# Reordering the Vector engine's tail: last expert-tile evacuations and the sums for the later output chunks

A Trainium2 kernel in raw Bass, reviewed for correctness before it was run.

## The reference

~~~python
import numpy as np
import jax
import jax.numpy as jnp
def _softmax(x, axis=-1):
    return jax.nn.softmax(x, axis=axis)
def _gelu(x):
    return jax.nn.gelu(x, approximate=True)
def _silu(x):
    return jax.nn.silu(x)
def _sigmoid(x):
    return jax.nn.sigmoid(x)
def _layernorm(x, axis=-1, eps=1e-05):
    m = jnp.mean(x, axis=axis, keepdims=True)
    v = jnp.var(x, axis=axis, keepdims=True)
    return (x - m) / jnp.sqrt(v + eps)
def _scatter_add(tgt, idx, src, axis=0):
    return tgt.at[idx].add(src)
def _segment_sum(src, seg, n):
    return jax.ops.segment_sum(src, seg, n)
kernel_name = 'mk_seq_preln_d1_jaxref_r8_c82277'
def setup_inputs(seed: int=0):
    np.random.seed(seed)
    _w = jnp.asarray
    def _L0_attn_setup():
        import jax, jax.numpy as jnp
        import numpy as np
        D_ATT_IN = 128
        NUM_HEADS = 16
        D_Q = 64
        D_V = 64
        D_MODEL = 128
        def _trunc_normal(key, shape, std):
            return jax.random.truncated_normal(key, -3.0, 3.0, shape, dtype=jnp.float32) * std
        key = jax.random.key(seed)
        k_x, k_q, k_k, k_v, k_o = jax.random.split(key, 5)
        def init_w(k, out_f, in_f):
            s = np.sqrt(2.0 / (in_f + out_f))
            return _trunc_normal(k, (out_f, in_f), s)
        return {'in_features': jax.random.normal(k_x, (4, 256, D_ATT_IN), dtype=jnp.float32), 'w_q': init_w(k_q, NUM_HEADS * D_Q, D_ATT_IN), 'w_k': init_w(k_k, NUM_HEADS * D_Q, D_ATT_IN), 'w_v': init_w(k_v, NUM_HEADS * D_V, D_ATT_IN), 'w_o': init_w(k_o, D_MODEL, NUM_HEADS * D_V)}
    _L0_attn_in = _L0_attn_setup()
    def _L0_ffn_setup():
        import jax, jax.numpy as jnp
        import numpy as np
        E, K, D, H = (8, 2, 128, 256)
        B, S = (1, 128)
        def _grouped_swiglu(x_sorted, counts, w1, w2, w3):
            if hasattr(jax.lax, 'ragged_dot'):
                gs = counts.astype(jnp.int32)
                h = jax.nn.silu(jax.lax.ragged_dot(x_sorted, w1, gs)) * jax.lax.ragged_dot(x_sorted, w3, gs)
                return jax.lax.ragged_dot(h, w2, gs)
            pos = jnp.arange(x_sorted.shape[0])
            eid = jnp.searchsorted(jnp.cumsum(counts), pos, side='right')
            out = jnp.zeros((x_sorted.shape[0], w2.shape[-1]), x_sorted.dtype)
            for e in range(w1.shape[0]):
                xm = jnp.where((eid == e)[:, None], x_sorted, 0.0)
                he = jax.nn.silu(xm @ w1[e]) * (xm @ w3[e])
                out = out + he @ w2[e]
            return out
        key = jax.random.key(seed)
        k0, k1, k2, k3, k4 = jax.random.split(key, 5)
        sD = 1.0 / np.sqrt(D)
        sH = 1.0 / np.sqrt(H)
        return {'hidden_states': jax.random.normal(k0, (B, S, D), jnp.float32), 'gate_w': jax.random.normal(k1, (E, D), jnp.float32) * sD, 'w1': jax.random.normal(k2, (E, D, H), jnp.float32) * sD, 'w2': jax.random.normal(k3, (E, H, D), jnp.float32) * sH, 'w3': jax.random.normal(k4, (E, D, H), jnp.float32) * sD}
    _L0_ffn_in = _L0_ffn_setup()
    _d = {'L0_attn_in_features': _L0_attn_in['in_features'], 'L0_attn_w_q': _L0_attn_in['w_q'], 'L0_attn_w_k': _L0_attn_in['w_k'], 'L0_attn_w_v': _L0_attn_in['w_v'], 'L0_attn_w_o': _L0_attn_in['w_o'], 'L0_ffn_gate_w': _L0_ffn_in['gate_w'], 'L0_ffn_w1': _L0_ffn_in['w1'], 'L0_ffn_w2': _L0_ffn_in['w2'], 'L0_ffn_w3': _L0_ffn_in['w3']}
    _x0 = _d['L0_attn_in_features']
    _d['L0_attn_in_features'] = jax.random.normal(jax.random.fold_in(jax.random.key(seed), 1), (4, 1024, 128), dtype=_x0.dtype)
    del _x0
    return _d
def reference(L0_attn_in_features, L0_attn_w_q, L0_attn_w_k, L0_attn_w_v, L0_attn_w_o, L0_ffn_gate_w, L0_ffn_w1, L0_ffn_w2, L0_ffn_w3):
    def _L0_attn_ref(in_features, w_q, w_k, w_v, w_o):
        import jax, jax.numpy as jnp
        import numpy as np
        D_ATT_IN = 128
        NUM_HEADS = 16
        D_Q = 64
        D_V = 64
        D_MODEL = 128
        def _trunc_normal(key, shape, std):
            return jax.random.truncated_normal(key, -3.0, 3.0, shape, dtype=jnp.float32) * std
        q = jnp.einsum('oi,bsi->bso', w_q, in_features)
        k = jnp.einsum('oi,bsi->bso', w_k, in_features)
        v = jnp.einsum('oi,bsi->bso', w_v, in_features)
        s = in_features.shape[-2]
        scores = jnp.einsum('bqd,bkd->bqk', q, k) / jnp.sqrt(jnp.asarray(k.shape[-1], q.dtype))
        causal = jnp.tril(jnp.ones((s, s), dtype=bool))
        scores = jnp.where(causal[None, :, :], scores, -jnp.inf)
        att = jax.nn.softmax(scores, axis=-1)
        ctx = jnp.einsum('bqk,bkd->bqd', att, v)
        return jnp.einsum('oi,bsi->bso', w_o, ctx)
    def _L0_ffn_ref(hidden_states, gate_w, w1, w2, w3):
        import jax, jax.numpy as jnp
        import numpy as np
        E, K, D, H = (8, 2, 128, 256)
        B, S = (1, 128)
        def _grouped_swiglu(x_sorted, counts, w1, w2, w3):
            if hasattr(jax.lax, 'ragged_dot'):
                gs = counts.astype(jnp.int32)
                h = jax.nn.silu(jax.lax.ragged_dot(x_sorted, w1, gs)) * jax.lax.ragged_dot(x_sorted, w3, gs)
                return jax.lax.ragged_dot(h, w2, gs)
            pos = jnp.arange(x_sorted.shape[0])
            eid = jnp.searchsorted(jnp.cumsum(counts), pos, side='right')
            out = jnp.zeros((x_sorted.shape[0], w2.shape[-1]), x_sorted.dtype)
            for e in range(w1.shape[0]):
                xm = jnp.where((eid == e)[:, None], x_sorted, 0.0)
                he = jax.nn.silu(xm @ w1[e]) * (xm @ w3[e])
                out = out + he @ w2[e]
            return out
        x = hidden_states.reshape(-1, D)
        N = x.shape[0]
        scores = jax.nn.softmax(x @ gate_w.T, axis=-1)
        top_scores, sel = jax.lax.top_k(scores, K)
        sel_flat = sel.T.reshape(-1)
        scores_flat = top_scores.T.reshape(-1)
        order = jnp.argsort(sel_flat, stable=True)
        tok_sorted = order % N
        scores_sorted = scores_flat[order]
        counts = jnp.bincount(sel_flat, length=E)
        x_sorted = x[tok_sorted]
        y = _grouped_swiglu(x_sorted, counts, w1, w2, w3)
        weighted = y * scores_sorted[:, None]
        out = jnp.zeros((N, D), x.dtype).at[tok_sorted].add(weighted)
        return out.reshape(hidden_states.shape)
    x = L0_attn_in_features
    x = x + _L0_attn_ref(_layernorm(x, axis=-1), L0_attn_w_q, L0_attn_w_k, L0_attn_w_v, L0_attn_w_o)
    x = x + _L0_ffn_ref(_layernorm(x, axis=-1), L0_ffn_gate_w, L0_ffn_w1, L0_ffn_w2, L0_ffn_w3)
    return x
_drawn_inputs = setup_inputs
def setup_inputs(seed=0):
    import zlib
    import numpy as np
    out = dict(_drawn_inputs(seed))
    spreads = {}
    factors = {}
    for name, (base, spread) in spreads.items():
        noise = np.random.default_rng([zlib.crc32(name.encode()), seed]).standard_normal(out[name].shape)
        drawn = base * np.exp(spread * noise) if base else spread * noise
        out[name] = jnp.asarray(drawn.astype(out[name].dtype))
    for name, factor in factors.items():
        out[name] = (out[name] * factor).astype(out[name].dtype)
    return out
~~~

## The kernel before

This version passed the check below.

Parts that the change does not touch are left out, as marked.

~~~python
from contextlib import ExitStack
import numpy as np
import concourse.bass as bass
from concourse import mybir
P = 128
B, S, D = 4, 1024, 128
E, H, K = 8, 256, 2
F_ATT = 1024
EPS = 1e-5
N_TOK = B * S
QT = S // P
N_TILES = B * QT
HALF_QT = QT // 2
ORDER = list(range(HALF_QT))
for _b in range(B):
    for _i in range(HALF_QT):
        late = [_b * QT + HALF_QT + _i]
        early = [(_b + 1) * QT + _i] if _b + 1 < B else []
        ORDER += late + early
assert sorted(ORDER) == list(range(N_TILES))
FC = F_ATT // P
GROUPS = [(a, 4) for a in range(0, N_TILES, 4)]
MOST = max(n for _, n in GROUPS)
NG = len(GROUPS)
ROWS_RING = 16
DMAS = (4, 5)
GROUPS_OF = {a + n: gr for gr, (a, n) in enumerate(GROUPS) for n in range(GROUPS[gr][1])}
ROW = D + 4
VG = D + E
COL_DEST, COL_W = D, D + 1
STRETCH = N_TOK + P
LANES = 8
OUT_LANES = 2 * LANES
MOST_TILES = (K * N_TOK + E * (P - 1)) // P
NT = MOST_TILES
LISTED = -(-NT // LANES) * LANES
SPARE = LISTED - K * N_TOK // P
HALF = 4
ROWS_HALF = K * P * sum(n for _, n in GROUPS[:HALF + 1])
NT0 = (ROWS_HALF - E * (P - 1)) // P // LANES * LANES
NEAR = 16
FAR, LATER = 6, 63
SOWN = 3
LEVELS = (HALF, FAR, len(GROUPS) - 1, len(GROUPS) - 1)
SEG = len(LEVELS) * E
# ... lines 46 to 49 left out
N_PARTS = 5
REST_AT = [8, 9, 10, 12, 14, 16, 18]
M0 = NT0 // LANES
XS_ROWS = E * STRETCH + SPARE * P
YB_ROWS = K * N_TOK + (E + SPARE) * P
MASK = -3.0e38
IN_RANGE = "counts add up to K * N_TOK, and the expert number of a list entry is clamped to E - 1"
WIDE = H // P * D
SET = 2 * H
LIST0 = 4
RING, AHEAD = 4, 3
LEAD, LAG = 4, 3
FIN = 4
SOW_LAG = 5
STORED = (K * P * (N_TILES - SOWN) + E * (P - 1)) // P
BY_PE = NT - STORED
NF = N_TILES // FIN
ZF = 3
CHUNKS = [(0, 2), (4, 4), (6, 4), (12, 4), (14, 4), (20, 4), (22, 4), (28, 2)]
N_EARLY, N_LATER = 5, 7
FETCH_AT = [66, 67, 68, 69, 70]
ADD_AT = [59, 61, 62, 64, 65]
REST_OF = (STORED // OUT_LANES, STORED % OUT_LANES)
# ... lines 73 to 76 left out
XT_LEAD, TV_LEAD, S_LEAD = 3, 2, 1
STAT1_GROUP, STAT1_EARLY = 4, 12
WARM, WARM_ON = 5, 8
NORM1_LEAD, NORM1_BY_DVE = 4, 8
PV_LAG, X1_LAG, NORM2_LAG = 1, 2, 3
ROUTE_LAG, RANK_LAG, WEIGH_LAG = 2, 3, 4
def build(nc, x, w_q, w_k, w_v, w_o, gate_w, w1, w2, w3, out):
    f32, bf16 = mybir.dt.float32, mybir.dt.bfloat16
    i32, u32 = mybir.dt.int32, mybir.dt.uint32
    ALU, ACT, AX = mybir.AluOpType, mybir.ActivationFunctionType, mybir.AxisListType
    ds = bass.ds
    xs = nc.dram_tensor("expert_rows", (XS_ROWS, ROW), f32, kind="Internal").ap()
    yb = nc.dram_tensor("choice_rows", (YB_ROWS, D), f32, kind="Internal").ap()
    ctx = ExitStack()
    with ctx:
        def sb(name, shape, dt=f32):
            return ctx.enter_context(nc.sbuf_tensor(name, shape, dt))
        def pb(name):
            return ctx.enter_context(nc.psum_tensor(name, [P, 512], f32))
        def sem(name):
            return ctx.enter_context(nc.semaphore(name))
        three = sb("three", [P, K + 1, N_TILES, VG])
        X = three[:, 0, :, :]
        done = sb("done", [P, N_EARLY, FIN, D])
        W = sb("W", [P, E * SET])
        We = W[:, :].rearrange("p (e c) -> p e c", e=E)
# ... lines 103 to 117 left out
        XX = sb("XX", [P, N_TILES, P])
        TL = three[:, 1:, :, :].rearrange("p k t c -> p (k t c)")[:, 0:N_TILES * (P + VG)].rearrange(
# ... lines 120 to 125 left out
        PT = sb("PT", [P, 2, S])
        woT = PT[:, 0, 0:FC * P].rearrange("p (c q) -> p c q", c=FC)
        MT = PT[:, 1, 0:P]
# ... lines 129 to 142 left out
        NL = len(LEVELS)
# ... lines 144 to 163 left out
        pS = [ctx.enter_context(nc.psum_tensor(f"scores{i}", [P, 1024], f32)) for i in range(2)]
# ... lines 165 to 196 left out
        sum2, last0, last1 = sem("sum2"), sem("last0"), sem("last1")
        assert NF - N_EARLY == LAG
        yf_in = [sem(f"yf_in{c}") for c in range(NF)]
        sum0, sum1, out_done = sem("sum0"), sem("sum1"), sem("out_done")
        N_DESTS = 2 + (NF - 2) // 2
        N_CONST, N_PADS, M_TILES = 6, 12 + K * N_DESTS, LISTED // LANES
# ... lines 203 to 230 left out
        RANKS = pM[:, 0:(MOST + 2) * E]
        LAST_SLOT = N_TILES - 1 + LANES
        LAST_WIDE = N_TILES - HALF_QT
        assert RANK_LAG <= LANES
        assert BY_PE <= len(pick) and STORED // OUT_LANES == (NT - 1) // OUT_LANES
        LAST = NF - 1
        yv = yb[0:K * N_TOK, :].rearrange("(k c p i) d -> p k c i d", k=K, c=NF, i=FIN)
# ... lines 238 to 241 left out
        PAIR = [0, 1, 7, 0, 1, 7, 6, 0]
        LAST_TURN = NT - LEAD
        ACC = [bank[7], bank[6]]
# ... lines 245 to 250 left out
        def pair_before(t):
            return next((n for n in range(t - 1, -1, -1) if pair_bank(n) == pair_bank(t)), None)
        assert pair_bank(LAST_TURN - 1) == 6 and pair_bank(LAST_TURN - 2) == 7 and STORED >= LAST_TURN - LAG
        assert all(pair_before(t) == t - RING for t in range(LANES, LAST_TURN + 1))
        def stores_in(eng, t0, t1):
# ... lines 256 to 258 left out
        def fetch_last(eng, k):
            eng.dma_start(yf[:, LAST - N_EARLY, k, :, :], yv[:, k, LAST, :, :]).then_inc(yf_in[LAST], 16)
        def write_last(eng, h):
            n, z = pieces(LAST)[h]
            eng.wait_ge(last1, h + 1)
            eng.dma_start(ov[:, n:n + z, :], X[:, n:n + z, 0:D]).then_inc(out_done, 16)
        block = ctx.enter_context(nc.Block())
        @block.sync
        def _(sp):
# ... lines 268 to 290 left out
            for k in range(K):
                sp.dma_start(yv[:, k, LAST, :, :], padrows[:, 0:FIN, 0:D]).then_inc(y_zero, 16)
            def load(m, pads=(), between=False):
                _, firsts = nc.values_load_multi_w_load_instructions(
                    row0[0:1, ds(m * LANES, LANES)], engines=[sp.engine], min_val=0, max_val=XS_ROWS - P,
                    skip_runtime_bounds_check_because=IN_RANGE)
                for j, r in enumerate(firsts):
                    if isinstance(m, int) and m * LANES + j >= NT:
                        break
                    if not isinstance(m, int) or m >= 1:
# ... lines 301 to 322 left out
            def fetch(c):
                for k in range(K):
                    if c < N_EARLY:
                        for n, z in pieces(c):
                            i = 0 if n == CHUNKS[c][0] else 2
                            sp.dma_start(three[:, 1 + k, n:n + z, 0:D], yv[:, k, c, i:i + z, :]).then_inc(yf_in[c], 16)
                    else:
                        sp.dma_start(yf[:, c - N_EARLY, k, :, :], yv[:, k, c, :, :]).then_inc(yf_in[c], 16)
            def write(c):
                sp.wait_ge(sum0, c + 1)
# ... lines 333 to 344 left out
            for m in range(FETCH_AT[0] // LANES, M_TILES):
                load(m, between=True)
            for c in range(N_EARLY):
                write(c)
            stores_in(sp, 0, LATER)
            for c in range(N_EARLY, LAST):
                fetch(c)
            stores_in(sp, LATER, STORED)
# ... lines 353 to 356 left out
        def _(pool):
# ... lines 358 to 386 left out
            def routing_constants():
                for k in range(K):
                    D_ = dests[:, :, k].bitcast(u32)
# ... lines 390 to 400 left out
                for to in (stretch0[:, :], stretchb[:, 0, :]):
                    nc.gpsimd.iota(to, [[STRETCH, E]], base=0, channel_multiplier=0,
                                   allow_small_or_imprecise_dtypes=True).then_inc(pads_rdy, 1)
                nc.gpsimd.iota(place_of_tok[:, :, :], [[1, SOWN], [FIN, P]], base=LAST * FIN * P + FIN - SOWN, channel_multiplier=0,
                               allow_small_or_imprecise_dtypes=True).then_inc(pads_rdy, 1)
                nc.gpsimd.iota(iotat[:, :], [[1, LISTED]], base=0, channel_multiplier=0,
# ... lines 407 to 419 left out
            def store(r, q):
                pool.wait_ge(y_rdy, r * OUT_LANES + q + 1)
                if not isinstance(r, int):
                    pool.sem_inc(held, 1)
                    pool.wait_ge(step_mm, r * OUT_LANES + q + 2 + LAG)
                    pool.sem_inc(held, 1)
                nc.gpsimd.indirect_dma_start(
# ... lines 427 to 481 left out
        def _(pe):
# ... lines 483 to 523 left out
            def ranks(gr):
# ... lines 525 to 530 left out
                R_ = RANKS[:, 0:n * E].rearrange("p (a e) -> p a e", a=n)
# ... lines 532 to 611 left out
            def pair(m, j, w):
# ... lines 613 to 615 left out
                if static and used is None:
                    pe.wait_ge(*((xT_rdy, 2 * t + 2) if t < 2 else (x1_rdy, N_TILES - 1) if b is pO else (place_rdy, NG)))
                elif static and used < LAG:
                    pe.wait_ge(xT_rdy, used + LEAD + 1)
                else:
                    pe.wait_ge(y_rdy, used - LAG + 1)
                if not static or t < LAST_TURN:
                    n = (j + LEAD) % LANES
                    pe.wait_ge(xt_in[n], 16 * (m + (j + LEAD) // LANES + 1))
                    i = nc.tensor.transpose(b[:, 0:P], xt[:, n, 0:D], identf[:, :])
                if not static or t >= LAG:
                    pe.wait_ge(g_rdy, t - LAG + 1)
                    for c in range(H // P):
                        i = mm(b[:, P:P + D], g[:, (j - LAG) % RING, c * P:(c + 1) * P], w2_sb[:, ds(w + c * D, D)],
                               start=c == 0, stop=c == H // P - 1)
                i.then_inc(step_mm, 1)
# ... lines 632 to 636 left out
            def step(m, j, w):
# ... lines 638 to 640 left out
                if m_is_0 and has_xx(N_TILES + j):
                    transposes(N_TILES + j)
                pair(m, j, w[LIST0 + j - LAG])
                if static and t >= STORED + SOW_LAG:
                    sow(t - SOW_LAG)
# ... lines 646 to 684 left out
            w = weights_of(M_TILES - 1)
            for j in range(NT - (M_TILES - 1) * LANES):
                step(M_TILES - 1, j, w)
            for t in range(NT - LAG, NT):
                pair(*divmod(t + LAG, LANES), w[LIST0 + t % LANES])
                if t - 2 >= STORED:
                    sow(t - 2)
            sow(NT - 2)
            sow(NT - 1)
        @block.scalar
        def _(act):
# ... lines 696 to 736 left out
            for s in range(-XT_LEAD, LAST_SLOT + 1):
# ... lines 738 to 745 left out
                if s >= N_TILES:
                    stage(*divmod(s - N_TILES + AHEAD, LANES), w[s - N_TILES + AHEAD])
                    silu(0, s - N_TILES)
                if s == -XT_LEAD:
# ... lines 750 to 784 left out
            w = weights_of(M_TILES - 1, LANES - AHEAD)
            last = NT - (M_TILES - 1) * LANES
            for j in range(last):
                if j + AHEAD < last:
# ... lines 789 to 791 left out
            fetch_last(act, 1)
            for c in range(N_EARLY, N_LATER):
                act.wait_ge(sum1, c + 1)
                for n, z in pieces(c):
# ... lines 796 to 798 left out
        def _(dve):
# ... lines 800 to 981 left out
                elif part == 3:
                    jumps(NT1, segments, base)
                elif part == 4:
                    experts_of(t, segments)
                elif part == 5:
                    jumped(t, segments)
                else:
                    for n in range(1, NL):
                        link(v.scalar_tensor_tensor(
                            out=e_of[:, t], in0=past[:, :].rearrange("p (t e) -> p t e", e=SEG)[:, :, n * E - 1],
                            scalar=float(-E), in1=e_of[:, t], op0=ALU.mult, op1=ALU.add))
                    places_of(t, base)
            def out_head(h):
                dve.wait_ge(head_mm, h + 1)
                v.tensor_copy(xT[:, 2 * h:2 * h + 2, :],
                              bank[h][:, 0:2 * P].rearrange("p (n c) -> p n c", n=2)).then_inc(xT_rdy, 2)
            def keep_places(r, q):
                if not isinstance(r, int) or r >= 1:
                    dve.wait_ge(y_out[q], 16 * r)
                v.tensor_copy(ycol[:, q, :], xt[:, q % LANES, COL_DEST:COL_W + 1]).then_inc(ycol_rdy, 1)
            def out_pair(r, q):
                t = r * OUT_LANES + q
                b = bank[pair_bank(t if isinstance(r, int) else OUT_LANES + q % RING)]
                dve.wait_ge(step_mm, t + 1)
                if not isinstance(r, int) or t < LAST_TURN:
                    v.tensor_copy(xT[:, (q + LEAD) % RING, :], b[:, 0:P]).then_inc(xT_rdy, 1)
                    keep_places(r + (q + LEAD) // OUT_LANES, (q + LEAD) % OUT_LANES)
                if not isinstance(r, int) or t >= LAG:
                    n = (q - LAG) % OUT_LANES
                    v.tensor_scalar(ysb[:, n, :], b[:, P:P + D], ycol[:, n, 1:2], None, ALU.mult).then_inc(y_rdy, 1)
            def gated(m, j):
                dve.wait_ge(sil_rdy, m * LANES + j + 1)
                v.tensor_tensor(g[:, j % RING, :], sil[:, j % RING, :], bank[2 + j % RING][:, H:2 * H],
                                ALU.mult).then_inc(g_rdy, 1)
            def low_places():
                q = STORED % OUT_LANES
                dve.wait_ge(ycol_rdy, NT)
                v.tensor_scalar(lowi[:, :], ycol[:, q:q + BY_PE, 0].bitcast(u32), N_TOK - 1, None,
                                ALU.bitwise_and).then_inc(low_rdy, 1)
                dve.wait_ge(low_rdy, 1)
                v.tensor_copy(lowf[:, :], lowi[:, :]).then_inc(lowf_rdy, 1)
            def picks(t):
                n = t - STORED
                dve.wait_ge(lowf_rdy, 1)
                v.tensor_scalar(pick[n], place_of_tok[:, :, :].rearrange("p i q -> p (i q)"), lowf[:, n:n + 1], None,
                                ALU.is_equal).then_inc(pick_rdy, 1)
            def tile_step(r, q):
                def of(q):
                    return r * (OUT_LANES // LANES) + q // LANES, q % LANES
                out_pair(r, q)
                gated(*of(q))
            def statistics(u0):
                for u in range(u0, u0 + STAT1_GROUP):
                    stats1(u)
                for u in range(u0, u0 + STAT1_GROUP):
                    aggregate1(u)
                variance1(u0)
            dve.wait_ge(gw_in, 16)
            v.tensor_reduce(gsum[:, :], gw_sb[:, :], AX.X, ALU.add).then_inc(gsum_rdy, 1)
            dve.wait_ge(gsum_rdy, 1)
            v.tensor_scalar(gmean[:, :], gsum[:, :], 1.0 / D, None, ALU.mult).then_inc(gmean_rdy, 1)
            dve.wait_ge(gmean_rdy, 1)
            v.tensor_scalar(gwc[:, :], gw_sb[:, :], gmean[:, 0:1], None, ALU.subtract).then_inc(gwc_rdy, 1)
            dve.wait_ge(gwT_mm, 1)
            v.tensor_copy(M_sb[:, VG:], pO[:, 0:E]).then_inc(gwT_rdy, 1)
            dve.wait_ge(woT_mm, FC // 2)
            v.tensor_copy(woT[:, 0:FC // 2, :].rearrange("p c q -> p (c q)"), pT[0][:, :]).then_inc(woT_lo_rdy, 1)
            dve.wait_ge(x_head, 16)
            statistics(0)
            for u in range(NORM1_LEAD):
                norm1(u)
            spread1(0)
            dve.wait_ge(MG_mm, 1)
            v.tensor_copy(M_sb[:, P:VG], pO[:, 0:E]).then_inc(MG_rdy, 1)
            dve.wait_ge(x_next, 32)
            statistics(STAT1_GROUP)
            maximum(0)
            spread1(STAT1_GROUP)
            norm1(STAT1_GROUP)
            norm1(STAT1_GROUP + 1)
            for s in range(0, N_TILES):
                u1, u2 = s + STAT1_EARLY, s - X1_LAG
                seen = [] if s == 0 else [u1 - 1, u1] if s == 1 else [u1] if is_tile(u1) else []
                if s == ROUTE_LAG:
                    dve.wait_ge(pads_rdy, N_PADS)
                if s == 1:
                    dve.wait_ge(x_tail, 32)
                if u1 < N_TILES and token_tile(u1) == (B - 1) * QT:
                    dve.wait_ge(x_far, 16)
                if s == X1_LAG:
                    inverses(0)
                for u in seen:
                    stats1(u)
                if is_tile(u2):
                    attend(u2)
                for u in seen:
                    aggregate1(u)
                if is_tile(u2):
                    stats2(u2)
                if is_tile(s + 1 + NORM1_LEAD) and (s + 1 + NORM1_LEAD) % STAT1_GROUP == 0:
                    shift1(s + 1 + NORM1_LEAD)
                    spread1(s + 1 + NORM1_LEAD)
                if is_tile(u2):
                    aggregate2(u2)
                if is_tile(s + S_LEAD):
                    maximum(s + S_LEAD)
                if s == 0:
                    norm1(STAT1_GROUP + 2)
                    norm1(STAT1_GROUP + 3)
                    dve.wait_ge(x_mid, 32)
                    statistics(2 * STAT1_GROUP)
                if is_tile(u1) and u1 % STAT1_GROUP == STAT1_GROUP - 1:
                    variance1(u1 - STAT1_GROUP + 1)
                if is_tile(u2):
                    variance2(u2)
                if is_tile(s - NORM2_LAG):
                    norm2(s - NORM2_LAG)
                if group_at(s, RANK_LAG) is not None:
                    spread(group_at(s, RANK_LAG))
                if is_tile(s - ROUTE_LAG):
                    top_values(s - ROUTE_LAG)
                if u2 % 2 == 1 and 0 < u2 < N_TILES - X1_LAG - 1:
                    inverses(u2 + 1)
                if is_tile(s - ROUTE_LAG):
                    top_experts(s - ROUTE_LAG)
                if group_at(s, ROUTE_LAG) is not None:
                    route(group_at(s, ROUTE_LAG))
                if group_at(s, RANK_LAG) is not None:
                    places(group_at(s, RANK_LAG))
                    place_rows(group_at(s, RANK_LAG))
                if group_at(s, WEIGH_LAG) is not None:
                    weigh_rows(group_at(s, WEIGH_LAG))
                part = s - (GROUPS[HALF][0] + GROUPS[HALF][1] - 1 + RANK_LAG)
                if 0 <= part < N_PARTS:
                    list_full(part)
            def end_of(u):
                if u % 2 == 0:
                    inverses(u)
                attend(u)
                stats2(u)
                aggregate2(u)
                variance2(u)
            u, gr = N_TILES - 1, NG - 1
            end_of(u - 1)
            for h in range(2):
                out_head(h)
                for n in range(2):
                    keep_places(0, 2 * h + n)
            norm2(u - 2)
            top_values(u - 1)
            top_experts(u - 1)
            end_of(u)
            top_values(u)
            top_experts(u)
            route(gr)
            tile_step(0, 0)
            norm2(u - 1)
            tile_step(0, 1)
            norm2(u)
            spread(gr)
            tile_step(0, 2)
            places(gr)
            place_rows(gr)
            tile_step(0, 3)
            weigh_rows(gr)
            for j in range(4, LANES):
                tile_step(0, j)
            pairs = X[:, :, 0:D].rearrange("p (n t) d -> p n t d", t=2)
            def add_choice(c, k):
                a, apart = CHUNKS[c]
                Xc = pairs[:, a // 2:a // 2 + apart // 2 + 1:apart // 2, :, :]
                if k == 0:
                    dve.wait_ge(yf_in[c], 16 * K)
                else:
                    dve.wait_ge(sum0, c + 1)
                v.tensor_tensor(Xc, Xc, yf[:, c - N_EARLY, k, :, :].rearrange("p (n t) d -> p n t d", t=2),
                                ALU.add).then_inc([sum0, sum1][k], 1)
            def add_both(c, h):
                a, apart = CHUNKS[c]
                n = a + h * apart
                dve.wait_ge(yf_in[c], 16 * K * len(pieces(c)))
                v.tensor_reduce(done[:, c, 2 * h:2 * h + 2, :], three[:, :, n:n + 2, 0:D].rearrange("p k t d -> p t d k"), AX.X,
                                ALU.add).then_inc([sum0, sum1][h], 1)
            for t in range(LANES, OUT_LANES + LAG):
                tile_step(0, t)
                if t in REST_AT:
                    list_rest(REST_AT.index(t))
            with dve.Fori(1, (NT0 + NEAR) // OUT_LANES) as r:
                for q in range(LAG, OUT_LANES + LAG):
                    tile_step(r, q)
            for t in range(NT0 + NEAR + LAG, NT):
                tile_step(t // OUT_LANES, t % OUT_LANES)
                for k in range(K):
                    if t - k in ADD_AT:
                        add_both(ADD_AT.index(t - k), k)
                if t == NT - LEAD - 1:
                    low_places()
                for n in range(2):
                    if STORED <= STORED + 2 * (t - NT + LEAD) + n < NT:
                        picks(STORED + 2 * (t - NT + LEAD) + n)
            out_pair(*divmod(NT, OUT_LANES))
            add_choice(N_EARLY, 0)
            out_pair(*divmod(NT + 1, OUT_LANES))
            add_choice(N_EARLY, 1)
            out_pair(*divmod(NT + 2, OUT_LANES))
            for k in range(K):
                add_choice(N_EARLY + 1, k)
            n1 = N_TILES - SOWN
            dve.wait_ge(sown_mm, 1)
            for i in range(SOWN - 2):
                v.tensor_tensor(X[:, n1 + i, 0:D], X[:, n1 + i, 0:D], ACC[0][:, i * D:(i + 1) * D],
                                ALU.add).then_inc(sum2, 1)
            v.tensor_tensor(X[:, N_TILES - 2:, 0:D], X[:, N_TILES - 2:, 0:D],
                            ACC[1][:, 0:2 * D].rearrange("p (n d) -> p n d", d=D), ALU.add).then_inc(sum2, 1)
            dve.wait_ge(yf_in[LAST], 16 * K)
            for h, (n, z) in enumerate(pieces(LAST)):
                at = n - CHUNKS[LAST][0]
                dve.wait_ge(sum2, min(SOWN - 2, 1) if h == 0 else SOWN - 1)
                v.tensor_tensor(X[:, n:n + z, 0:D], X[:, n:n + z, 0:D], yf[:, LAST - N_EARLY, 0, at:at + z, :],
                                ALU.add).then_inc(last0, 1)
                dve.wait_ge(last0, h + 1)
                v.tensor_tensor(X[:, n:n + z, 0:D], X[:, n:n + z, 0:D], yf[:, LAST - N_EARLY, 1, at:at + z, :],
                                ALU.add).then_inc(last1, 1)
_INS = ["L0_attn_in_features", "L0_attn_w_q", "L0_attn_w_k", "L0_attn_w_v", "L0_attn_w_o",
        "L0_ffn_gate_w", "L0_ffn_w1", "L0_ffn_w2", "L0_ffn_w3"]
_OUT = (B, S, D)
def kernel(**inputs):
    import concourse.bacc as bacc
    from concourse.bass_utils import run_bass_kernel_spmd
    nc = bacc.Bacc("TRN2", target_bir_lowering=False, num_devices=1)
    arrays, args = {}, []
    for name in _INS:
        a = np.ascontiguousarray(inputs[name])
        arrays[name] = a
        args.append(nc.dram_tensor(name, a.shape, mybir.dt.from_np(a.dtype), kind="ExternalInput").ap())
    out = nc.dram_tensor("out", _OUT, mybir.dt.float32, kind="ExternalOutput").ap()
    build(nc, *args, out)
    result = run_bass_kernel_spmd(nc, [arrays], core_ids=[0])
    return result.results[0]["out"]
~~~

## The change

The change simplifies the end of the Vector engine's program. The evacuations of the last pair turns were interleaved with the residual sums of chunks 5 and 6; they now run first in one loop, followed by all four sums in a nested loop. PE's one-hot accumulation of the last tiles can then get its scaled rows without waiting behind sums that depend on DRAM fetches. Bounds are written with `LAG`, `N_EARLY` and `LAST` instead of unrolled calls.

~~~diff
--- before.py
+++ after.py
@@ -1178,15 +1178,13 @@
                     low_places()
                 for n in range(2):
                     if STORED <= STORED + 2 * (t - NT + LEAD) + n < NT:
                         picks(STORED + 2 * (t - NT + LEAD) + n)
-            out_pair(*divmod(NT, OUT_LANES))
-            add_choice(N_EARLY, 0)
-            out_pair(*divmod(NT + 1, OUT_LANES))
-            add_choice(N_EARLY, 1)
-            out_pair(*divmod(NT + 2, OUT_LANES))
-            for k in range(K):
-                add_choice(N_EARLY + 1, k)
+            for t in range(NT, NT + LAG - 1):
+                out_pair(*divmod(t, OUT_LANES))
+            for c in range(N_EARLY, LAST):
+                for k in range(K):
+                    add_choice(c, k)
             n1 = N_TILES - SOWN
             dve.wait_ge(sown_mm, 1)
             for i in range(SOWN - 2):
                 v.tensor_tensor(X[:, n1 + i, 0:D], X[:, n1 + i, 0:D], ACC[0][:, i * D:(i + 1) * D],
~~~

## The check

The check is the build for the chip, then a run in the instruction-level simulator with its race detector on. The run must end, and the outputs must be finite and agree with the reference within bounds. The ways it can end:

A. it passes
B. a data race: two accesses to the same memory (SBUF, PSUM or DRAM) that nothing orders, a PSUM bank conflict among them
C. a semaphore race: a wait that different increments can meet, or an increment or clear that is not ordered with a wait and can change what the wait sees
D. deadlock or hang: instructions wait on each other for ever, whether the build finds the cycle, the simulator stops, or the run times out
E. NaN or inf turns up in an output or on the way
F. wrong values: finite, but they differ from the reference by more than the check allows
G. a read of memory that was never written or still holds another tile's data, or an access out of bounds
H. the build refuses the kernel: no space, an operand or instruction that the hardware rules do not allow, or a check of the builder such as low-precision accumulation
I. the chip stops the program with an error

## The review, before the run

**Constants.** `MOST_TILES = (8192 + 8*127)//128 = 71`, so NT = 71. `STORED = (256*29 + 1016)//128 = 65`, so BY_PE = 6. NF = 8, N_EARLY = 5, LAST = 7. LAG = 3 from `LEAD, LAG = 4, 3`, and `assert NF - N_EARLY == LAG` agrees. LAST_TURN = 67.

**Least trusted place: the bound of the new `out_pair` loop.** The old code called `out_pair` for NT, NT + 1 and NT + 2, which are turns 71, 72 and 73. The new loop is `for t in range(NT, NT + LAG - 1)`, which is `range(71, 73)` and yields 71 and 72 only. Turn 73 is gone.

PE still issues three drain turns. `for t in range(NT - LAG, NT): pair(*divmod(t + LAG, LANES), ...)` covers t = 68, 69, 70, which are turns 71, 72 and 73. Turn 73 computes the output of tile 70, and no DVE instruction now scales it into `ysb`.

**y_rdy count.** `out_pair(t)` increments y_rdy once for each t >= LAG.
- The prologue covers turns 0 to 7 and then 8 to 18, so turns 3 to 18 give 16 increments.
- NT0 = 32 and NEAR = 16, so `dve.Fori(1, 3)` has r = 1, 2 with q = 3..18. That is turns 19 to 50, 32 increments.
- `range(NT0 + NEAR + LAG, NT)` is turns 51 to 70, 20 increments.
- The new loop adds 2.

The total is 70. Before the change it was 71, one per tile.

**Who needs the 71st.** Pool stores tiles 0 to 64 only, so its y_rdy waits go up to 65 and are met. Tiles 65 to 70 go through PE's `sow`: 65 in `step`, 66 to 68 in the drain loop, then `sow(NT - 2)` and `sow(NT - 1)`. The body of `sow` is not shown. It must read the scaled row tile in `ysb` written by DVE, and the old version passed under the race detector, so `sow(70)` has to wait for that write. The only increment attached to it is y_rdy's 71st, which never comes.

**The chain after that.**
- PE stops in `sow(NT - 1)`, so the final `sown_mm` increment is not issued.
- DVE finishes the four sums and stops at `dve.wait_ge(sown_mm, 1)`.
- `sum2`, `last0` and `last1` never advance, so `write_last`'s `eng.wait_ge(last1, h + 1)` blocks the engines that write the last chunk.

No engine can release another. If `sow` somehow did not wait on y_rdy, the missing scale would instead show as a race, a read of stale `ysb`, or wrong rows. That is the residual risk.

**Checked and safe.**
- Order of the sums: `range(N_EARLY, LAST)` is c = 5, 6 with k = 0, 1, the same four calls in the same relative order.
- sum0: five increments from `add_both` with h = 0, then 6 and 7. `add_choice(5, 1)` waits for 6 and `add_choice(6, 1)` for 7; both are met.
- sum1: reaches 6 and 7, matching Scalar's `act.wait_ge(sum1, c + 1)` for c = 5, 6.
- yf_in[5] and yf_in[6]: K = 2 fetches of 16 each meet `16 * K`. These fetches follow stores of tiles that do not need the delayed sums.
- Earlier evacuation of turns 71 and 72: each waits `step_mm >= t + 1`. PE needs only y_rdy and g_rdy for them, not the sums, so moving them forward adds no cycle.
- X slices in the sums are disjoint from `ysb` and the PSUM banks, so the reorder itself creates no conflict.
- Turn 73's PSUM result is simply left unread, and shapes and dtypes of the surviving instructions are unchanged.

Chances: A 2%, B 2%, C 1%, D 92%, E 0.5%, F 1.5%, G 0.5%, H 0.5%, I 0%.

Forecast: D.

## The result

The version deadlocked.

~~~text
DeadlockException: Deadlock detected!
simulate(): machine quiescent with 7 timeline(s) still parked — deadlock:
  core 0 I-3291: parked on SemWait { wait: SyncWait { sync_type: semaphore, id: 213, ant_name: Some("y_rdy"), wait_mode: sem_ge_imm, wait_value: Some(71), wait_reg: None }, receive_overhead_ns: 12 }
  core 0 I-4178: parked on SemWait { wait: SyncWait { sync_type: semaphore, id: 221, ant_name: Some("last1"), wait_mode: sem_ge_imm, wait_value: Some(2), wait_reg: None }, receive_overhead_ns: 4 }
  core 0 I-5731: parked on SemWait { wait: SyncWait { sync_type: semaphore, id: 218, ant_name: Some("sown_mm"), wait_mode: sem_ge_imm, wait_value: Some(1), wait_reg: None }, receive_overhead_ns: 7 }
  core 0 I-5732: parked on DeviceAcquire { device: Engine { engine: DVE, component: WAIT_STAGE }, role: OTHER, parts: DeviceParts { mask: 65535, mode: 0 } }
  core 0 I-5734: parked on DeviceAcquire { device: Engine { engine: DVE, component: WAIT_STAGE }, role: OTHER, parts: DeviceParts { mask: 65535, mode: 0 } }
  core 0 I-5756: parked on SemWait { wait: SyncWait { sync_type: semaphore, id: 96, ant_name: Some("barrier_Pool_Activation_PE_DVE_SP_gather"), wait_mode: sem_ge_imm, wait_value: Some(4), wait_reg: None }, receive_overhead_ns: 8 }
  core 0 I-584: parked on SemWait { wait: SyncWait { sync_type: semaphore, id: 221, ant_name: Some("last1"), wait_mode: sem_ge_imm, wait_value: Some(1), wait_reg: None }, receive_overhead_ns: 0 }
  The program has branches, so an instruction said to be still to come may never run.
  Core 0: PE is stuck at I-3291 (EventSemaphore, just before kernel.py:559): y_rdy (Sem213) is 70 and must be >= 71. Everything found on this core that adds to it has run; DVE I-5721 (TensorScalarPtr, kernel.py:1011) is the last in program order.
  Core 0: SP is stuck at I-584 (DMACopy, kernel.py:264): last1 (Sem221) is 0 and must be >= 1. DVE I-5737 (TensorTensor, kernel.py:1201) would add 1, but comes 4 instructions after I-5731, where DVE is stuck; 1 more instruction would add to it.
  Core 0: PL is stuck at I-5756 (EventSemaphore, just after kernel.py:426): barrier_Pool_Activation_PE_DVE_SP_gather (Sem96) is 0 and must be >= 4. ACT I-5747 (Drain, just after kernel.py:264) would add 1, but comes 2 instructions after I-4178, where ACT is stuck; 3 more instructions would add to it.
  Core 0: ACT is stuck at I-4178 (DMACopy, kernel.py:264): last1 (Sem221) is 0 and must be >= 2. DVE I-5737 (TensorTensor, kernel.py:1201) would add 1, but comes 4 instructions after I-5731, where DVE is stuck; 1 more instruction would add to it.
[cut]
~~~

## The repair

A later version passed the same check. Against the failing version:

~~~diff
--- before.py
+++ after.py
@@ -1173,19 +1173,19 @@
                 tile_step(t // OUT_LANES, t % OUT_LANES)
                 for k in range(K):
                     if t - k in ADD_AT:
                         add_both(ADD_AT.index(t - k), k)
                 if t == NT - LEAD - 1:
                     low_places()
                 for n in range(2):
                     if STORED <= STORED + 2 * (t - NT + LEAD) + n < NT:
                         picks(STORED + 2 * (t - NT + LEAD) + n)
-            for t in range(NT, NT + LAG - 1):
+            for t in range(NT, NT + LAG):
                 out_pair(*divmod(t, OUT_LANES))
             for c in range(N_EARLY, LAST):
                 for k in range(K):
                     add_choice(c, k)
             n1 = N_TILES - SOWN
             dve.wait_ge(sown_mm, 1)
             for i in range(SOWN - 2):
                 v.tensor_tensor(X[:, n1 + i, 0:D], X[:, n1 + i, 0:D], ACC[0][:, i * D:(i + 1) * D],
                                 ALU.add).then_inc(sum2, 1)
~~~

## Why

**The fault.** Each tile's output needs one `out_pair` call on DVE. Tile n is evacuated at turn n + LAG, under `if not isinstance(r, int) or t >= LAG:`, and that instruction carries `.then_inc(y_rdy, 1)`. With NT = 71 and LAG = 3, the last tile, 70, belongs to turn 73.

The changed loop is `for t in range(NT, NT + LAG - 1)`, which gives turns 71 and 72. The three unrolled calls it replaced were NT, NT + 1 and NT + 2, that is 71, 72 and 73. The new stop drops turn 73.

**The arithmetic.** The y_rdy increments are:
- turns 3 to 18: 16
- the `Fori` with r = 1, 2 and q = 3..18, turns 19 to 50: 32
- turns 51 to 70: 20
- turns 71 and 72: 2

The sum is 70. The tool reports that y_rdy "is 70 and must be >= 71" and that "Everything found on this core that adds to it has run". It names DVE kernel.py:1011 as the last adder; counting printed lines on from the marker `# ... lines 800 to 981 left out`, that is the `tensor_scalar` in `out_pair`.

**The order of events.**
- PE still issues three drain turns in `for t in range(NT - LAG, NT):`, then `sow(NT - 2)` and `sow(NT - 1)`. It parks on y_rdy >= 71. Source line 559 lies among the lines left out. The value 71 fits tile 70, hence `sow(NT - 1)`; `pair`'s own wait, `used - LAG + 1`, cannot reach 71, because `used` would have to be 73.
- DVE, after turn 72, runs the four `add_choice` calls and parks at `dve.wait_ge(sown_mm, 1)`. It waits for PE, whose accumulation is unfinished.
- SP and ACT park on `last1` >= 1 and >= 2 in `write_last`. Those increments follow DVE's parked wait.
- Pool waits at the closing barrier for the other engines.

This is not two engines each holding what the other needs. PE's increment exists nowhere in the program, so no release of DVE would help PE. All the other parked instructions follow from that.

**The repair.** Its single changed line, `for t in range(NT, NT + LAG):`, restores turn 73. DVE then waits for step_mm >= 74, which PE's turns 0 to 73 supply, scales tile 70 into `ysb` and raises y_rdy to 71. This cures the fault: the missing work is done, and no wait is weakened.

The reordering is kept unchanged in the passing version. Moving the evacuations ahead of the sums and nesting `for c in range(N_EARLY, LAST):` therefore had nothing to do with the hang.

**Not settled.** The body of `sow` is not printed, so its exact wait and the place that increments `sown_mm` are inferred. Had it not waited (not run), `ysb` slot 6, tile 70's slot, would still have held tile 54's row, since both tiles map to `(q - LAG) % OUT_LANES` = 6. No run shows whether the reorder saves time.

## On a chip

Yes, a chip would hang too: the program executes only 70 increments of y_rdy against a wait for 71, so PE would never pass it. The Trainium skill's page "Debugging Trainium Hangs" lists unsatisfiable semaphore waits as a cause of kernel hangs and describes the execute timing out. This rests on the code's counts, the wait for 71 in the tool's message and that page; no chip run is shown.

## The review in hindsight

The review was right in both cause and letter. The deciding step was to expand the new range into numbers, "yields 71 and 72 only", and set it against PE's drain loop, which still issues turns 71, 72 and 73. It then totalled y_rdy over every loop to 70, against 71 before the change, and the tool printed that same 70 against a required 71.

It also followed the consequence through engines in the right order: PE in `sow(NT - 1)`, DVE at `sown_mm`, then the waiters on `last1`. It found the reorder itself harmless, and the repaired version, which keeps the reorder, bears that out.

Because the body of `sow` was hidden, it argued the wait from the earlier pass under the race detector. The tool's printed wait for y_rdy >= 71 bears that out, and the review kept a small chance for a race or wrong values in case the wait did not exist.

## What to carry to other kernels

When unrolled calls are folded into a loop, write out the values the new range yields and compare them with the calls it replaces. In a lagged pipeline, compare the consumer's drain range with the producer's own drain loop; here both must cover LAG turns. Then total each semaphore over prologue, loop and drain against the largest wait on it, because one missing increment at the tail stops the engine that waits for the full count, and with it the engines that wait on that engine's later work.
